# A change to a kernel

A Trainium2 kernel in raw Bass. Each change is traced through the code before it is run; then its result is given, and at the end why.

## The inputs

From the reference program:

~~~python
kernel_name = 'mk_flamingo_gated_d1_seqx_r4_0a0707'
~~~

The reference program's inputs, by name, type and shape:

~~~text
x: float32 [4, 1024, 256]
ctx_768: float32 [4, 154, 192]
mask_BxS2_bk0: bool [4, 154]
g_xattn: float32 [1]
g_ffn: float32 [1]
L0_xattn_W_q: float32 [256, 512]
L0_xattn_W_k: float32 [192, 512]
L0_xattn_W_v: float32 [192, 512]
L0_xattn_W_o: float32 [512, 256]
L0_xattn_b_o: float32 [256]
L0_ffn_gate_w: float32 [32, 256]
L0_ffn_e_bias: float32 [32]
L0_ffn_up_w: float32 [32, 128, 256]
L0_ffn_down_w: float32 [32, 256, 128]
L0_ffn_shared_up_w: float32 [512, 256]
L0_ffn_shared_down_w: float32 [256, 512]
~~~

## The kernel

This version passes the check below. Parts that the changes do not touch are left out, as marked.

~~~python
from contextlib import ExitStack
import concourse.bass as bass
from concourse import mybir
F32 = mybir.dt.float32
BF16 = mybir.dt.bfloat16
I32 = mybir.dt.int32
U32 = mybir.dt.uint32
U8 = mybir.dt.uint8
ALU = mybir.AluOpType
ACT = mybir.ActivationFunctionType
AX_X = mybir.AxisListType.X
P = 128
EPS = 1e-5
BIG = 3.0e38
RSQRT_MAGIC = 1597463007.0
ROUTED_SCALE = 2.5
N_TOK, D = 4096, 256
NB, J = 4, 154
NH, DH, INNER = 8, 64, 512
KC, MC = D // P, INNER // P
NE, NG, GE, TOPG, TOPK = 32, 8, 4, 4, 6
NT = N_TOK // P
TB = 4
NBLK = NT // TB
HJ = NH * J
NCH = -(-HJ // P)
# ... lines 27 to 29 left out
REGION = N_TOK + P
# ... lines 31 to 50 stand in the diff
SEG_END = (12, 20, 28, NT)
DONE = [-(-((TOPK * P * t + NE * (P - 1)) // P) // 2) for t in SEG_END[:-1]]
# ... lines 53 to 56 left out
def flamingo_block(nc, x, ctx_t, mask, g_xattn, g_ffn, w_q, w_k, w_v, w_o, b_o, gate_t, e_bias,
                   w_sh, w_moe, consts, out):
    x_tiles = x.rearrange("(t p) d -> p t d", p=P)
# ... lines 60 to 63 left out
    with ExitStack() as ctx:
        def sb(name, shape, dt):
            return ctx.enter_context(nc.sbuf_tensor(name, shape, dt))
        def sem(name):
            return ctx.enter_context(nc.semaphore(name))
# ... lines 69 to 77 stand in the diff
        down_sh = w_shared[:, 1024:2048].rearrange("p (s n) -> p s n", s=4)
        gate_w = sb("gate_w", [P, KC, NE], F32)
        cst = sb("cst", [P, C_ALL], F32)
        ident = cst[:, C_EYE:C_EYE + P]
        iota_e = cst[:, C_IOTA:C_IOTA + NE]
# ... lines 83 to 89 stand in the diff
        gates = sb("gates", [P, 2], F32)
        tanh_g = sb("tanh_g", [P, 2], F32)
        tri_bf = sb("tri_bf", [P, P], BF16)
        ones_bf = sb("ones_bf", [P, P], BF16)
        pad_row = sb("pad_row", [P, ROW], F32)
        st1 = sb("st1", [P, 4, 6], F32)
        mv1 = sb("mv1", [P, NT, 2], F32)
        rstd1 = sb("rstd1", [P, NT], F32)
# ... lines 98 to 102 left out
        x_n1 = sb("x_n1", [P, 2, D], F32)
        x1t = sb("x1t", [P, KC, P], F32)
        x_n2 = sb("x_n2", [P, 8, ROW], F32)
        mid = sb("mid", [P, 12 * ROW + 2 * 1024], F32)
# ... lines 107 to 110 left out
        h_shared = [h_late, h_odd] * 3 + [h_late, h_late]
# ... lines 112 to 118 stand in the diff
        h_t = att[:, 1536:2048].rearrange("p (r n) -> p r n", r=2)
        x2t = [a.rearrange("p (c n) -> p c n", c=KC) for a in (
# ... lines 121 to 124 left out
        parts_sb = [a.rearrange("p (k d) -> p k d", k=TOPK) for a in (
            big[:, TAIL:TAIL + TOPK * D], big[:, TAIL + TOPK * D:TAIL + 2 * TOPK * D],
            x_n2[:, :, :].rearrange("p t d -> p (t d)")[:, 0:TOPK * D])]
# ... lines 128 to 144 stand in the diff
        sel = sb("sel", [P, TB, NE], BF16)
        run = sb("run", [P, (NSEG + 1) * NE], BF16)
# ... lines 147 to 157 stand in the diff
        pair_w = sb("pair_w", [P, 4, 4, 2], F32)
# ... lines 159 to 180 stand in the diff
        s_const = sem("constants_loaded")
        s_mrow = sem("mask_row_loaded")
        s_sh = sem("shared_weights_loaded")
        s_we = [sem(f"expert_weights_loaded_{i}") for i in range(3)]
        s_clr = sem("buffers_cleared")
# ... lines 186 to 192 stand in the diff
        s_xn1 = sem("normed_1")
# ... lines 194 to 201 left out
        s_rs = sem("sum_inverted")
# ... lines 203 to 208 stand in the diff
        s_x2p = sem("normed_2_t_psum")
# ... lines 210 to 215 left out
        s_dn2 = sem("late_shared_out_psum")
# ... lines 217 to 222 stand in the diff
        s_slot = sem("slots_ready")
# ... lines 224 to 228 left out
        s_tab = sem("tile_table_psum")
        s_end = sem("expert_ends_ready")
        s_row = sem("tile_table_ready")
# ... lines 232 to 244 left out
        s_pl2 = [sem(f"late_parts_loaded_{i}") for i in range(N_LAST)]
# ... lines 246 to 288 stand in the diff
                sp.load(regs[q % 4], end_i[0:1, 4 * q:4 * q + 4])
                for j in range(4):
                    at = sp.snap(regs[q % 4][j], min_val=0, max_val=DUMMY)
                    sp.dma_start(rows[bass.ds(at, P), :], pad_row[:]).then_inc(s_zf, 16)
# ... lines 293 to 314 left out
            for i in range(4):
                sp.wait_ge(s_ys[i], 32 * (N_PAIRS // 4))
            for i in range(N_LAST):
                sp.dma_start(sums[:, i, :, :].rearrange("p k d -> p (k d)"), part_tiles[NT - N_LAST + i]).then_inc(s_pl2[i], 16)
            for t in range(PART_LOAD[100], NT - N_LAST):
                store(t)
# ... lines 321 to 341 stand in the diff
                nc.gpsimd.tensor_tensor(p3, p3, rsum[:, T % 2, :].unsqueeze(2).broadcast_to([P, NH, J]),
                                        ALU.mult).then_inc(s_pn, 1)
# ... lines 344 to 362 left out
        def _(act):
# ... lines 364 to 380 left out
            for g, (kind, b, n) in enumerate(groups):
                if g % 2:
                    continue
                bank = RING_BANKS[g % 7]
                act.wait_ge(s_mp, g + 1)
                if g == FIRST_Q + 1:
# ... lines 387 to 406 stand in the diff
                    act.wait_ge(s_ptp, 3 * T - 6)
# ... lines 408 to 412 left out
# ... lines 413 to 421 stand in the diff
                    act.wait_ge(s_dn, 2 * (i - 1))
                h = h_shared[i][:, s, :]
                A.activation(h, ps[:, s, :], ACT.Relu).then_inc(s_relu, 1)
# ... lines 425 to 436 left out
            def save_x2t(b, j):
                act.wait_ge(s_x2p, 2 * b + j + 1)
                if b == NBLK - 1:
                    act.wait_ge(s_av, NT)
                A.activation(x2t[b][:, :, 256 * j:256 * j + 256].rearrange("p c (t n) -> p c t n", t=2),
                             ps[:, 5 - j, :].rearrange("p (t c n) -> p c t n", t=2, c=KC), ACT.Copy).then_inc(s_x2t, 1)
# ... lines 443 to 458 stand in the diff
# ... lines 459 to 465 left out
# ... lines 466 to 471 stand in the diff
# ... lines 472 to 527 left out
        def _(dve):
# ... lines 529 to 547 left out
            V.tensor_scalar(mask_bf[:].rearrange("p b j -> p (b j)"), mask_u8, -1.0, BIG / DH, ALU.add, ALU.mult).then_inc(s_mask, 1)
# ... lines 549 to 571 stand in the diff
                    continue
                bank = RING_BANKS[g % 7]
                dve.wait_ge(s_mp, g + 1)
# ... lines 575 to 599 stand in the diff
                V.tensor_reduce(nmax[:, T % 2, h:h + n], ps[:, q, 0:n * J].rearrange("p (a j) -> p a j", a=n),
                                op=ALU.max, axis=AX_X, negate=True).then_inc(s_max, 1)
            def invert(T):
                dve.wait_ge(s_exp, 3 * T + 3)
# ... lines 604 to 609 stand in the diff
                dve.drain()
                V.bn_aggr(mv2[:, T % (2 * TB), :], st2[:])
            def norm_out(b):
# ... lines 613 to 619 stand in the diff
                    T = TB * b + i
                    V.tensor_scalar(normed(T)[:, 0:D], x_all[:, T, :], mv[:, i, 0:1], rstd2[:, i:i + 1],
                                    ALU.subtract, ALU.mult).then_inc(s_xn2, 1)
            def add_shared(i, h):
                dve.wait_ge(s_dn, 2 * i + h + 1)
                x2 = x_all[:, TB * i + 2 * h:TB * i + 2 * h + 2, :].rearrange("p t d -> p (t d)")
                V.scalar_tensor_tensor(x2, ps[:, 6 + h, :], tanh_g[:, 1:2], x2, ALU.mult, ALU.add).then_inc(s_acc, 1)
            def add_late(t):
                dve.wait_ge(s_dn2, t - TB * GAP + 1)
                V.scalar_tensor_tensor(x_all[:, t, :], ps[:, 5, t % 2 * D:(t % 2 + 1) * D], tanh_g[:, 1:2], x_all[:, t, :],
# ... lines 630 to 637 stand in the diff
                V.tensor_tensor(biased[:], score[:], bias_e[:].unsqueeze(1).broadcast_to([P, TB, NE]), ALU.add)
# ... lines 639 to 645 left out
# ... lines 646 to 694 stand in the diff
                V.tensor_scalar(total[:], total[:], 1e-20, None, ALU.add)
                dve.drain()
                V.reciprocal(total[:], total[:])
# ... lines 698 to 726 stand in the diff
                    norm_in(T + 2)
# ... lines 728 to 736 stand in the diff
                    router_groups((T - 8) // 4)
                if T % 4 == 1 and T >= 9:
# ... lines 739 to 758 stand in the diff
            dve.drain()
            V.tensor_copy(tiles_c, tiles_i)
# ... lines 761 to 785 stand in the diff
            def pick_rows(q):
                for p in (2 * q, 2 * q + 1):
                    dve.wait_ge(s_ld[p % 6], 32 * (p // 6 + 1))
# ... lines 789 to 795 stand in the diff
                V.tensor_tensor(pick[:], r[:, :, R_W:R_W + 2 * TOPK].rearrange("p a (c k) -> p a c k", c=2),
# ... lines 797 to 853 left out
        def _(pe):
# ... lines 855 to 873 left out
            for g, (kind, b, n) in enumerate(groups):
# ... lines 875 to 901 stand in the diff
            pe.wait_ge(s_mv, saved(1, len(groups) - 1))
# ... lines 903 to 937 left out
            def probs_t(T, g):
# ... lines 939 to 945 left out
                else:
                    pe.wait_ge(s_pt, 3 * T + 1)
                for c in range(4 * g, min(4 * g + 4, NCH)):
# ... lines 949 to 964 stand in the diff
                if j == 1:
                    pe.wait_ge(s_pt, 3 * min(TB * b + 6, NT))
                elif b >= 1:
                    pe.wait_ge(s_rkr, b)
                for i in range(2):
                    T = TB * b + 2 * j + i
                    for c in range(KC):
                        ins = nc.tensor.transpose(ps[:, 5 - j, i * 256 + c * P:i * 256 + (c + 1) * P],
                                                  normed(T)[:, c * P:(c + 1) * P], ident)
# ... lines 974 to 984 stand in the diff
                    pe.wait_ge(s_slot, b)
# ... lines 986 to 992 left out
            def up(i, s):
                if i == 0 and s == 0:
                    pe.wait_ge(s_sh, 16)
                    pe.wait_ge(s_exp, 3 * NT)
                if i == 0 and s == 3:
                    pe.wait_ge(s_pt, 3 * NT)
                if s == 0:
                    pe.wait_ge(s_x2t, 2 * i + 2)
                if i >= 1:
                    pe.wait_ge(s_relu, 4 * i + s - 3)
                for c in range(KC):
                    ins = M(ps[:, s, :], up_sh[:, c, s, :], x2t[i][:, c, :], start=c == 0, stop=c == KC - 1)
                ins.then_inc(s_up, 1)
# ... lines 1006 to 1024 left out
            def down_late(t):
# ... lines 1026 to 1029 left out
                for s in range(4):
# ... lines 1031 to 1055 stand in the diff
                    normed_2_t((T - 7) // 4, 0)
# ... lines 1057 to 1063 stand in the diff
            up(1, 1)
# ... lines 1065 to 1070 stand in the diff
            ranks(7)
            down(1)
            pe.wait_ge(s_slot, NBLK)
# ... lines 1074 to 1079 left out
            M(ps[:, 4, 384:512], cum_tri, tiles_f, start=True, stop=True, skip_group_check=True).then_inc(s_cum, 1)
# ... lines 1081 to 1087 stand in the diff
            for s in range(4):
# ... lines 1089 to 1166 left out
def kernel(x, ctx_768, mask_BxS2_bk0, g_xattn, g_ffn, L0_xattn_W_q, L0_xattn_W_k, L0_xattn_W_v, L0_xattn_W_o,
# ... lines 1168 to 1183 left out
    up, down = np.asarray(L0_ffn_up_w), np.asarray(L0_ffn_down_w)
# ... lines 1185 to 1187 left out
    sdn = np.asarray(L0_ffn_shared_down_w).reshape(D, 4, P).transpose(2, 1, 0).reshape(P, -1)
# ... lines 1189 to 1195 stand in the diff
    consts[:, C_EXP] = np.arange(P) % NE
# ... lines 1197 to 1222 left out
~~~

## The check

Each version is built for the chip and then run in the instruction-level simulator with its race detector on. The run must end, and the outputs must be finite and agree with the reference within bounds. A version can fail by a data race, a semaphore race, a deadlock, NaN or inf, wrong values, a read of memory that it has not written, or a refusal by the build. The simulator fills memory that was never written with NaN and refuses most reads of bytes that still belong to an earlier tile.

## Change 1, to the kernel above

~~~diff
--- before.py
+++ after.py
@@ -31,20 +31,24 @@
 N_TILES = 224
 N_PAIRS = N_TILES // 2
 DUMMY = NE * REGION
-WIN = P + 2 * J + P
-U_SIZE, K_SIZE = NCH * D, MC * NB * J
-K_AT = NB * U_SIZE
-Q_AT = K_AT + K_SIZE
-PROB_AT = Q_AT + MC * P
+WIN = P + J + P
+CHUNK_HEADS = [tuple(h for h in range(NH) if h * J < (c + 1) * P and (h + 1) * J > c * P) for c in range(NCH)]
+CHUNK_AT = [DH * sum(len(CHUNK_HEADS[i]) for i in range(c)) for c in range(NCH + 1)]
+V_GROUPS = ((0, 4), (4, 8), (8, 10))
+V_SIZE = CHUNK_AT[NCH]
+V_AT = NT * D
+K_AT = V_AT + NB * V_SIZE
+PROB_AT = K_AT + MC * NB * J
+Q_AT = PROB_AT + NCH * P
+ATT_AT = Q_AT + MC * P
 TAIL = NE * 512
 RING_BANKS = (0, 1, 2, 3, 4, 5, 7)
-FIRST_Q = 31
-EARLY_1 = 10
-AV = [(m, c) for m in range(MC) for c in range(NCH) if c * P < (2 * m + 2) * J and (c + 1) * P > 2 * m * J]
+FIRST_Q = 15
+HEAD_ORDER = ((0, 0), (1, 1), (0, 1), (1, 2), (2, 2), (3, 3), (2, 3), (3, 4), (4, 4), (5, 6), (4, 5), (5, 7), (4, 6),
+              (6, 7), (7, 8), (6, 8), (7, 9))
 C_EYE, C_IOTA, C_BASE, C_TRI, C_CUM, C_TILE, C_EXP, C_SEG, C_PAD, C_DST = 0, 128, 160, 192, 320, 448, 672, 673, 674, 675
 C_ALL = C_DST + TB * TOPK
 R_ID, R_W, R_TO, R_BASE, ROW = D, D + TOPK, D + 2 * TOPK, D + 3 * TOPK, D + 3 * TOPK + 2
-EARLY_2 = 15
 GAP = 7
 NSEG = 4
 ROW_0 = DUMMY - TOPK * N_TOK
@@ -69,9 +73,11 @@
         ps = ctx.enter_context(nc.psum_tensor("ps", [P, 8, 512], F32))
         x_all = sb("x_all", [P, NT, D], F32)
         big = sb("big", [P, TAIL + 4 * TB * P + TB * ROW + 560], F32)
-        maps_u = [big[:, b * U_SIZE:(b + 1) * U_SIZE].rearrange("p (c n) -> p c n", c=NCH) for b in range(NB)]
-        k_all = big[:, K_AT:Q_AT].rearrange("p (m n) -> p m n", m=MC)
-        q_t = big[:, Q_AT:PROB_AT].rearrange("p (m n) -> p m n", m=MC)
+        x_in = big[:, 0:V_AT].rearrange("p (t d) -> p t d", t=NT)
+        v_all = [big[:, V_AT + b * V_SIZE:V_AT + (b + 1) * V_SIZE] for b in range(NB)]
+        k_all = big[:, K_AT:PROB_AT].rearrange("p (m n) -> p m n", m=MC)
+        q_t = big[:, Q_AT:ATT_AT].rearrange("p (m n) -> p m n", m=MC)
+        att_t = big[:, ATT_AT:ATT_AT + INNER]
         w_exp = big[:, 0:TAIL].rearrange("p (e n) -> p e n", e=NE)
         w_shared = sb("w_shared", [P, 2048], F32)
         up_sh = w_shared[:, 0:1024].rearrange("p (c s n) -> p c s n", c=KC, s=4)
@@ -83,7 +89,7 @@
         base_e = cst[:, C_BASE:C_BASE + NE]
         cum_tri = cst[:, C_CUM:C_CUM + P]
         iota_t = cst[:, C_TILE:C_TILE + N_TILES]
-        exp_p = cst[:, C_EXP:C_EXP + 1]
+        exp_p = cst[:, C_EXP:C_EXP + 2]
         seg_0 = cst[:, C_SEG:C_SEG + 1]
         bias_e = sb("bias_e", [P, NE], F32)
         bias_o = sb("bias_o", [P, D], F32)
@@ -112,7 +118,8 @@
         x_n2b = big[:, TAIL + 4 * TB * P:TAIL + 4 * TB * P + TB * ROW].rearrange("p (t d) -> p t d", t=TB)
         hid_0 = hid[:, 0, :, :].rearrange("p s n -> p (s n)")
         att = sb("att", [P, 3 * NCH * P], F32)
-        prob = [att[:, 0:NCH * P], att[:, NCH * P:2 * NCH * P], big[:, PROB_AT:PROB_AT + NCH * P]]
+        prob = [att[:, 0:NCH * P], att[:, NCH * P:2 * NCH * P], big[:, PROB_AT:Q_AT]]
+        x_n2c = att[:, 0:TB * ROW].rearrange("p (t d) -> p t d", t=TB)
         prob_t = att[:, 2 * NCH * P:3 * NCH * P]
         xt = att[:, 0:1024].rearrange("p (r n) -> p r n", r=2)
         h_tok = att[:, 1024:1536].rearrange("p (r n) -> p r n", r=2)
@@ -128,17 +135,17 @@
         nmax = sb("nmax", [P, 2, NH], F32)
         esum = sb("esum", [P, 2, NH], F32)
         rsum = sb("rsum", [P, 2, NH], F32)
-        exp_l = sb("exp_l", [P, TB, NE], F32)
+        exp_t = sb("exp_t", [P, P], F32)
         score = sb("score", [P, TB, NE], F32)
         biased = sb("biased", [P, TB, NE], F32)
         mx = sb("mx", [P, TB, 16], F32)
         mn = sb("mn", [P, TB, 16], F32)
         grp = sb("grp", [P, 4, TB, NG], F32)
         best = sb("best", [P, TB, 8], F32)
-        best_i = sb("best_i", [P, TB, 8], U32)
-        best_f = sb("best_f", [P, TB, 8], F32)
-        hot_g = sb("hot_g", [P, TB, TOPG, NG], F32)
-        masked = sb("masked", [P, TB, NE], F32)
+        group_2 = sb("group_2", [P, TB, 12], F32)
+        group_r = sb("group_r", [P, TB, 12], F32)
+        masked = sb("masked", [P, TB, NE + 2], F32)
+        masked_r = sb("masked_r", [P, TB, NE + 2], F32)
         hot = sb("hot", [P, TB, TOPK, NE], F32)
         picked = sb("picked", [P, TB, TOPK, NE], F32)
         mask_u8 = picked[:, :, :, :].rearrange("p t k e -> p (t k e)")[:, 0:NB * J // 4].bitcast(U8)
@@ -147,11 +154,10 @@
         live = run[:, NSEG * NE:(NSEG + 1) * NE]
         run_d = sb("run_d", [P, NE], F32)
         total = sb("total", [P, TB], F32)
-        slot_e = sb("slot_e", [P, TB, NE], F32)
-        slot_f = sb("slot_f", [P, TB, TOPK], F32)
+        key = sb("key", [P, TB, NE], F32)
         slots = sb("slots", [P, NT, TOPK], U32)
         weight = sb("weight", [P, TB, TOPK], F32)
-        exp_b = sb("exp_b", [P, N_TILES], F32)
+        tile_key = sb("tile_key", [P, N_TILES], F32)
         to_spill = sb("to_spill", [P, 4], F32)
         is_e = sb("is_e", [P, 4, TOPK], F32)
         pick = sb("pick", [P, 4, 2, TOPK], F32)
@@ -159,22 +165,20 @@
         place = sb("place", [P, 4, 4], U32)
         tiles_i = x_n1[:, 0, :].bitcast(I32)
         tiles_f = x_n1[:, 0, 0:P]
-        row_0 = x_n1[0:1, 0, 0:N_TILES]
         spill = x_n1[:, 1, 0:N_TILES]
         tiles_c = x1t[:, :, :].rearrange("p c n -> p (c n)")
         inside = tiles_c[:, 0:N_TILES]
         skip_m = sb("skip_m", [P, P], F32)
-        exp_m = sb("exp_m", [P, P], F32)
         cum = sb("cum", [P, 1], F32)
         excl = sb("excl", [P, 1], F32)
+        skip = sb("skip", [P, 1], F32)[:]
         row_i = sb("row_i", [1, N_TILES], I32)
         exp_i = sb("exp_i", [1, N_TILES], I32)
         end_i = sb("end_i", [1, NE], I32)
         flat = hid[:, :, :, :].rearrange("p a s n -> p (a s n)")
         wk, wv, wq, wo = [flat[:, i * 1024:(i + 1) * 1024].rearrange("p (c n) -> p c n", c=n)
                           for i, n in enumerate((2, 2, KC, MC))]
-        ctx_s = prob_t[:, 0:2 * NB * J].rearrange("p (c n) -> p c n", c=2)
-        v_pad = mid[:, 0:2 * MC * WIN].rearrange("p (b m w) -> p b m w", b=2, m=MC)
+        ctx_w = mid[:, 0:2 * NB * WIN].rearrange("p (c b w) -> p c b w", c=2, b=NB)
         s_x = [sem(f"x_loaded_{i}") for i in range(4)]
         s_wk = sem("key_value_weights_loaded")
         s_wq = sem("query_output_weights_loaded")
@@ -186,7 +190,8 @@
         s_ready = sem("constants_ready")
         s_tanh = sem("tanh_ready")
         s_mask = sem("mask_row_ready")
-        s_mfix = sem("maps_completed")
+        s_wos = sem("output_weights_scaled")
+        s_xb = sem("output_bias_added")
         s_mp = sem("map_psum")
         s_ma = sem("map_saved_by_act")
         s_mv = sem("map_saved_by_dve")
@@ -203,6 +208,8 @@
         s_pn = sem("prob_ready")
         s_ptp = sem("prob_t_psum")
         s_pt = sem("prob_t")
+        s_hp = sem("heads_out_t_psum")
+        s_at = sem("heads_out_t")
         s_av = sem("attn_out_psum")
         s_x1 = sem("residual_ready")
         s_xn2 = sem("normed_2")
@@ -217,6 +224,7 @@
         s_acc2 = sem("late_shared_added")
         s_lg = sem("logits_psum")
         s_le = sem("logits_exp")
+        s_lt = sem("logits_exp_t_psum")
         s_sel = sem("selection_ready")
         s_rk = sem("rank_psum")
         s_rkr = sem("rank_taken")
@@ -246,43 +254,40 @@
         s_pp = sem("parts_psum")
         s_fin = sem("tile_finished")
         s_st = sem("output_stored")
-        norm_sets = [x_n2[:, 0:TB, :], x_n2[:, TB:2 * TB, :], x_n2b]
+        norm_sets = [x_n2[:, 0:TB, :], x_n2[:, TB:2 * TB, :], x_n2b, x_n2c]
+        def normed_blk(b):
+            return norm_sets[b % 3 if b < NBLK - 1 else 3]
         def normed(t):
-            return norm_sets[t // TB % 3][:, t % TB, :]
-        def normed_blk(b):
-            return norm_sets[b % 3]
+            return normed_blk(t // TB)[:, t % TB, :]
         block = ctx.enter_context(nc.Block())
         def map_groups():
             for b in range(0, NB, 2):
-                for kind in "kv":
-                    for m in range(MC):
-                        yield kind, b // 2, m
+                for m in range(MC):
+                    yield "k", b // 2, m
                 for i in range(2):
-                    for n in range(5):
-                        yield "u", b + i, n
+                    for n in range(len(V_GROUPS)):
+                        yield "v", b + i, n
         groups = list(map_groups())
-        first_of = {}
-        last_of = {}
-        for g, (kind, b, n) in enumerate(groups):
-            first_of.setdefault((kind, b), g)
-            last_of[kind, b] = g
         def saved(eng, g):
             return (g + 2) // 2 if eng == 0 else (g + 1) // 2
         @block.sync
         def _(sp):
-            for dst, src in ((wk, w_k), (ctx_s, ctx_t), (wv, w_v)):
+            for dst, src in ((wk, w_k), (ctx_w[:, :, :, P:P + J], ctx_t.rearrange("p c (b j) -> p c b j", b=NB)), (wv, w_v)):
                 sp.dma_start(dst, src).then_inc(s_wk, 16)
             for dst, src in ((wq, w_q), (wo, w_o)):
                 sp.dma_start(dst, src).then_inc(s_wq, 16)
             for i in range(4):
-                sp.dma_start(x_all[:, 8 * i:8 * i + 8, :], x_tiles[:, 8 * i:8 * i + 8, :]).then_inc(s_x[i], 16)
+                sp.dma_start(x_in[:, 8 * i:8 * i + 8, :], x_tiles[:, 8 * i:8 * i + 8, :]).then_inc(s_x[i], 16)
             sp.dma_start(w_shared[:], w_sh).then_inc(s_sh, 16)
             sp.wait_ge(s_ready, 1)
             sp.dma_start(rows[DUMMY:DUMMY + NE * P, :].rearrange("(t p) d -> p t d", p=P),
                          pad_row[:].unsqueeze(1).broadcast_to([P, NE, ROW])).then_inc(s_zf, 16)
-            for i, (a, b, tiles) in enumerate(((0, EARLY_1, 16), (EARLY_1, EARLY_2, 24), (EARLY_2, NE, 32))):
-                sp.wait_ge(s_av, tiles)
-                sp.dma_start(w_exp[:, a:b, :], w_moe[:, a:b, :]).then_inc(s_we[i], 16)
+            sp.wait_ge(s_xb, 4)
+            for i in range(2):
+                sp.wait_ge(s_xn1, NT // 2 * (i + 1))
+                sp.dma_start(w_exp[:, 8 * i:8 * i + 8, :], w_moe[:, 8 * i:8 * i + 8, :]).then_inc(s_we[i], 16)
+            sp.wait_ge(s_av, NT)
+            sp.dma_start(w_exp[:, 16:NE, :], w_moe[:, 16:NE, :]).then_inc(s_we[2], 16)
             sp.wait_ge(s_end, 1)
             regs = [[sp.alloc_register(f"sp_row_{i}_{j}") for j in range(4)] for i in range(4)]
             for q in range(NE // 4):
@@ -321,21 +326,23 @@
             sp.wait_ge(s_st, 16 * NT)
         @block.gpsimd
         def _(pool):
-            nc.gpsimd.memset(v_pad[:, :, :, :], 0.0)
+            for c in range(2):
+                nc.gpsimd.memset(ctx_w[:, c, :, 0:P], 0.0)
+                nc.gpsimd.memset(ctx_w[:, c, :, P + J:WIN], 0.0)
             for r in range(3):
                 nc.gpsimd.memset(prob[r][:, HJ:NCH * P], 0.0)
             nc.gpsimd.memset(pad_row[:], 0.0)
             for r in range(3):
                 nc.gpsimd.memset(norm_sets[r][:, :, R_BASE:ROW], 0.0)
-            nc.gpsimd.memset(skip_m[:], 0.0)
             nc.gpsimd.memset(run[:], 0.0)
+            nc.gpsimd.memset(group_2[:, :, NG:12], -BIG)
+            nc.gpsimd.memset(masked[:, :, NE:NE + 2], -BIG)
             nc.gpsimd.memset(ones_bf[:], 1.0).then_inc(s_clr, 1)
             pool.wait_ge(s_ready, 1)
-            for b in range(NB):
-                pool.wait_ge((s_ma, s_mv)[first_of["u", b] % 2], saved(first_of["u", b] % 2, first_of["u", b]))
-                nc.gpsimd.tensor_tensor(maps_u[b][:, 0, :], maps_u[b][:, 0, :], bias_o[:], ALU.add)
-                nc.gpsimd.tensor_tensor(maps_u[b][0:J - P, 1, :], maps_u[b][0:J - P, 1, :], bias_o[0:J - P, :],
-                                        ALU.add).then_inc(s_mfix, 1)
+            for i in range(4):
+                pool.wait_ge(s_x[i], 16)
+                nc.gpsimd.tensor_tensor(x_all[:, 8 * i:8 * i + 8, :], x_in[:, 8 * i:8 * i + 8, :],
+                                        bias_o[:].unsqueeze(1).broadcast_to([P, 8, D]), ALU.add).then_inc(s_xb, 1)
             def normalise(T):
                 pool.wait_ge(s_rs, T + 1)
                 p3 = prob[T % 3][:, 0:HJ].rearrange("p (h j) -> p h j", h=NH)
@@ -387,20 +394,15 @@
                     save_x1t(0)
                 if g == FIRST_Q + 3:
                     save_q(0)
+                if g == 8:
+                    act.wait_ge(s_wq, 32)
+                    A.activation(wo, wo, ACT.Copy, scale=tanh_g[:, 0:1]).then_inc(s_wos, 1)
                 if kind == "k":
                     A.activation(k_all[:, n, 2 * b * J:2 * (b + 1) * J], ps[:, bank, 0:2 * J], ACT.Copy,
                                  scale=DH ** -0.5).then_inc(s_ma, 1)
-                elif kind == "u":
-                    A.activation(maps_u[b][:, 2 * n:2 * n + 2, :].rearrange("p c n -> p (c n)"), ps[:, bank, :],
-                                 ACT.Copy, scale=tanh_g[:, 0:1]).then_inc(s_ma, 1)
                 else:
-                    if b == 1:
-                        act.wait_ge(s_mp, last_of["u", 1] + 1)
-                    for i in range(2):
-                        r = slice(i * DH, (i + 1) * DH)
-                        src = ps[r, bank, 0:2 * J].rearrange("p (b j) -> p b j", b=2)
-                        ins = A.activation(v_pad[r, :, n, P + i * J:P + (i + 1) * J], src, ACT.Copy)
-                    ins.then_inc(s_ma, 1)
+                    at, end = [CHUNK_AT[c] for c in V_GROUPS[n]]
+                    A.activation(v_all[b][:, at:end], ps[:, bank, 0:end - at], ACT.Copy).then_inc(s_ma, 1)
             def exps(T, q):
                 act.wait_ge(s_max, 3 * T + q + 1)
                 if q == 0 and T >= 3:
@@ -413,9 +415,12 @@
             def save_prob_t(T, g):
                 act.wait_ge(s_ptp, 3 * T + g + 1)
                 if g == 0 and T >= 1:
-                    act.wait_ge(s_av, T)
+                    act.wait_ge(s_hp, T)
                 n = 256 if g == 2 else 512
                 A.activation(prob_t[:, 512 * g:512 * g + n], ps[:, 3 + g % 2, 0:n], ACT.Copy).then_inc(s_pt, 1)
+            def save_heads(T):
+                act.wait_ge(s_hp, T + 1)
+                A.activation(att_t, ps[:, 7, :], ACT.Copy).then_inc(s_at, 1)
             def hidden(i, s):
                 act.wait_ge(s_up, 4 * i + s + 1)
                 if s == 0 and i >= 2:
@@ -443,16 +448,18 @@
             def logits_exp(b):
                 act.wait_ge(s_lg, b + 1)
                 if b >= 1:
-                    act.wait_ge(s_sel, b)
-                A.activation(exp_l[:, :, :].rearrange("p t e -> p (t e)"), ps[:, 5, 0:P], ACT.Exp, scale=-1.0).then_inc(s_le, 1)
-            for T in range(NT + 2):
+                    act.wait_ge(s_lt, b)
+                A.activation(exp_t[:], ps[:, 5, 0:P], ACT.Exp, scale=-1.0).then_inc(s_le, 1)
+            for T in range(NT + 3):
+                if T >= 3:
+                    save_heads(T - 3)
                 if T + 1 < NT:
                     save_x1t(T + 1)
-                if T >= 2:
+                if 2 <= T < NT + 2:
                     save_prob_t(T - 2, 0)
                 if T < NT:
                     exps(T, 0)
-                if T >= 2:
+                if 2 <= T < NT + 2:
                     save_prob_t(T - 2, 1)
                     save_prob_t(T - 2, 2)
                 if T < NT:
@@ -466,6 +473,7 @@
                 if T % 4 == 3 and T >= 7:
                     save_x2t((T - 7) // 4, 0)
                     save_x2t((T - 7) // 4, 1)
+            act.wait_ge(s_av, NT)
             for s in range(4):
                 hidden(0, s)
             save_x2t(7, 0)
@@ -549,23 +557,22 @@
             V.tensor_copy(tri_bf[:], cst[:, C_TRI:C_TRI + P])
             V.tensor_scalar(bias_o[:], bias_o[:], tanh_g[:, 0:1], None, ALU.mult)
             dve.wait_ge(s_clr, 1)
-            V.memset(pad_row[:, R_BASE:R_BASE + 1], 1.0)
-            V.tensor_copy(exp_m[:], exp_p.broadcast_to([P, P])).then_inc(s_ready, 1)
+            V.memset(pad_row[:, R_BASE:R_BASE + 1], 1.0).then_inc(s_ready, 1)
             def stats(t):
                 dve.wait_ge(s_x[t // 8], 16)
                 for i in range(2):
-                    V.bn_stats(st1[:, t % 4 + i, :], x_all[:, t + i, :])
+                    V.bn_stats(st1[:, t % 4 + i, :], x_in[:, t + i, :])
                 dve.drain()
                 for i in range(2):
                     V.bn_aggr(mv1[:, t + i, :], st1[:, t % 4 + i, :])
-            def norm_in_scale(t):
-                dve.drain()
-                n = slice(t, t + NT // 2)
+            def norm_in_scale(a, b):
+                dve.drain()
+                n = slice(a, b)
                 newton(mv1[:, n, 1], rstd1[:, n], nwt[:, 0, n], nwt[:, 1, n], nwt[:, 2, n])
             def norm_in(T):
                 if T >= 2:
                     dve.wait_ge(s_x1p, T - 1)
-                V.tensor_scalar(x_n1[:, T % 2, :], x_all[:, T, :], mv1[:, T, 0:1], rstd1[:, T:T + 1],
+                V.tensor_scalar(x_n1[:, T % 2, :], x_in[:, T, :], mv1[:, T, 0:1], rstd1[:, T:T + 1],
                                 ALU.subtract, ALU.mult).then_inc(s_xn1, 1)
             for g, (kind, b, n) in enumerate(groups):
                 if g % 2 == 0:
@@ -575,25 +582,15 @@
                 if kind == "k":
                     V.tensor_scalar(k_all[:, n, 2 * b * J:2 * (b + 1) * J], ps[:, bank, 0:2 * J], DH ** -0.5, None,
                                     ALU.mult).then_inc(s_mv, 1)
-                elif kind == "u":
-                    V.tensor_scalar(maps_u[b][:, 2 * n:2 * n + 2, :].rearrange("p c n -> p (c n)"), ps[:, bank, :],
-                                    tanh_g[:, 0:1], None, ALU.mult).then_inc(s_mv, 1)
                 else:
-                    if b == 1:
-                        dve.wait_ge(s_mp, last_of["u", 1] + 1)
-                    for i in range(2):
-                        r = slice(i * DH, (i + 1) * DH)
-                        src = ps[r, bank, 0:2 * J].rearrange("p (b j) -> p b j", b=2)
-                        ins = V.tensor_copy(v_pad[r, :, n, P + i * J:P + (i + 1) * J], src)
-                    ins.then_inc(s_mv, 1)
-                if g >= 7:
-                    stats(g - 7)
-                if g == 21:
-                    norm_in_scale(0)
+                    at, end = [CHUNK_AT[c] for c in V_GROUPS[n]]
+                    V.tensor_copy(v_all[b][:, at:end], ps[:, bank, 0:end - at]).then_inc(s_mv, 1)
+                if g == 7:
+                    for t in range(0, 8, 2):
+                        stats(t)
+                    norm_in_scale(0, 8)
                     norm_in(0)
                     norm_in(1)
-            stats(NT - 2)
-            norm_in_scale(NT // 2)
             def maxima(T, q):
                 dve.wait_ge(s_sc, 3 * T + q + 1)
                 h, n = BANK_0[q], BANK_H[q]
@@ -604,6 +601,7 @@
                 V.reciprocal(rsum[:, T % 2, :], esum[:, T % 2, :]).then_inc(s_rs, 1)
             def residual(T):
                 dve.wait_ge(s_av, T + 1)
+                dve.wait_ge(s_xb, T // 8 + 1)
                 V.tensor_tensor(x_all[:, T, :], ps[:, 7, 0:D], x_all[:, T, :], ALU.add).then_inc(s_x1, 1)
                 dve.drain()
                 V.bn_stats(st2[:], x_all[:, T, :])
@@ -613,7 +611,7 @@
                 dve.drain()
                 mv = mv2[:, b % 2 * TB:(b % 2 + 1) * TB, :]
                 newton(mv[:, :, 1], rstd2[:], nwt[:, 0, 0:TB], nwt[:, 1, 0:TB], nwt[:, 2, 0:TB])
-                if b >= 3:
+                if 3 <= b < NBLK - 1:
                     dve.wait_ge(s_x2p, 2 * (b - 2))
                     dve.wait_ge(s_sca[b % 3], 16 * 24 * (b // 3))
                 for i in range(TB):
@@ -630,8 +628,8 @@
                                        ALU.mult, ALU.add).then_inc(s_acc2, 1)
             first, other, low, chosen = [grp[:, i, :, :] for i in range(4)]
             def router_groups(b):
-                dve.wait_ge(s_le, b + 1)
-                V.tensor_scalar(score[:], exp_l[:], 1.0, None, ALU.add)
+                dve.wait_ge(s_lt, b + 1)
+                V.tensor_scalar(score[:].rearrange("p t e -> p (t e)"), ps[:, 5, 0:P], 1.0, None, ALU.add)
                 dve.drain()
                 V.reciprocal(score[:], score[:])
                 dve.drain()
@@ -646,49 +644,62 @@
                 dve.drain()
                 V.tensor_tensor(other, other, low, ALU.max)
                 dve.drain()
-                V.tensor_tensor(first, first, other, ALU.add)
-                dve.drain()
+                V.tensor_tensor(group_2[:, :, 0:NG], first, other, ALU.add)
+                dve.drain()
+            def router_select(b):
                 for i in range(TB):
-                    V.max(best[:, i, :], first[:, i, :])
+                    V.max(best[:, i, :], group_2[:, i, :])
+                dve.drain()
+                V.memset(best[:, :, TOPG:8], -BIG)
                 dve.drain()
                 for i in range(TB):
-                    V.max_index(best_i[:, i, :], best[:, i, :], first[:, i, :])
-                dve.drain()
-                V.tensor_copy(best_f[:], best_i[:])
-                dve.drain()
-                V.tensor_tensor(hot_g[:], iota_e[:, 0:NG].unsqueeze(1).unsqueeze(1).broadcast_to([P, TB, TOPG, NG]),
-                                best_f[:, :, 0:TOPG].unsqueeze(3).broadcast_to([P, TB, TOPG, NG]), ALU.is_equal)
-                dve.drain()
-                V.tensor_reduce(chosen, hot_g[:].rearrange("p t k g -> p t g k"), op=ALU.max, axis=AX_X)
-                dve.drain()
-                V.tensor_tensor(masked[:].rearrange("p t (g e) -> p t g e", g=NG),
+                    V.match_replace(group_r[:, i, :], best[:, i, :], group_2[:, i, :], -2.0e38)
+                dve.drain()
+                V.tensor_tensor(chosen, group_r[:, :, 0:NG], group_2[:, :, 0:NG], ALU.not_equal)
+                dve.drain()
+                V.tensor_tensor(masked[:, :, 0:NE].rearrange("p t (g e) -> p t g e", g=NG),
                                 biased[:].rearrange("p t (g e) -> p t g e", g=NG),
                                 chosen.unsqueeze(3).broadcast_to([P, TB, NG, GE]), ALU.mult)
                 dve.drain()
-                V.tensor_scalar(masked[:], masked[:], 0.0, None, ALU.add)
-                dve.drain()
-            def router_select(b):
+                V.tensor_scalar(masked[:, :, 0:NE], masked[:, :, 0:NE], 0.0, None, ALU.add)
+                dve.drain()
                 for i in range(TB):
                     V.max(best[:, i, :], masked[:, i, :])
                 dve.drain()
+                V.memset(best[:, :, TOPK:8], -BIG)
+                dve.drain()
                 for i in range(TB):
-                    V.max_index(best_i[:, i, :], best[:, i, :], masked[:, i, :])
-                dve.drain()
-                V.tensor_copy(best_f[:], best_i[:])
-                dve.drain()
-                V.tensor_tensor(hot[:], iota_e.unsqueeze(1).unsqueeze(1).broadcast_to([P, TB, TOPK, NE]),
-                                best_f[:, :, 0:TOPK].unsqueeze(3).broadcast_to([P, TB, TOPK, NE]), ALU.is_equal)
-                dve.drain()
-                V.tensor_copy(normed_blk(b)[:, :, R_ID:R_ID + TOPK], best_f[:, :, 0:TOPK])
-                V.tensor_reduce(sel[:], hot[:].rearrange("p t k e -> p t e k"), op=ALU.max, axis=AX_X).then_inc(s_sel, 1)
+                    V.match_replace(masked_r[:, i, :], best[:, i, :], masked[:, i, :], -2.0e38)
+                dve.drain()
+                V.tensor_tensor(sel[:], masked_r[:, :, 0:NE], masked[:, :, 0:NE], ALU.not_equal).then_inc(s_sel, 1)
+            def router_slots(b):
+                dve.wait_ge(s_rk, b + 1)
+                V.tensor_tensor(key[:], ps[:, 5, 0:P].rearrange("p (t e) -> p t e", t=TB),
+                                base_e.unsqueeze(1).broadcast_to([P, TB, NE]), ALU.add).then_inc(s_rkr, 1)
+                V.tensor_reduce(run_d[:], sel[:].rearrange("p t e -> p e t"), op=ALU.add, axis=AX_X)
+                dve.drain()
+                V.tensor_tensor(key[:], key[:], sel[:], ALU.mult)
+                V.tensor_tensor(live, live, run_d[:], ALU.add)
+                dve.drain()
+                for i in range(TB):
+                    V.max(best[:, i, :], key[:, i, :])
+                dve.drain()
+                V.tensor_copy(normed_blk(b)[:, :, R_ID:R_ID + TOPK], best[:, :, 0:TOPK])
+                V.tensor_scalar(slots[:, TB * b:TB * b + TB, :], best[:, :, 0:TOPK], -1.0, None, ALU.add)
+                if TB * (b + 1) in SEG_END[:-1]:
+                    seg = SEG_END.index(TB * (b + 1)) + 1
+                    V.tensor_copy(run[:, seg * NE:(seg + 1) * NE], live)
+                V.tensor_tensor(hot[:], key[:].unsqueeze(2).broadcast_to([P, TB, TOPK, NE]),
+                                best[:, :, 0:TOPK].unsqueeze(3).broadcast_to([P, TB, TOPK, NE]), ALU.is_equal)
+                dve.drain()
+                V.tensor_tensor(picked[:], hot[:], score[:].unsqueeze(2).broadcast_to([P, TB, TOPK, NE]), ALU.mult)
+                dve.drain()
             def router_weights(b):
                 r = normed_blk(b)
                 w = weight[:]
+                V.tensor_reduce(w, picked[:], op=ALU.add, axis=AX_X)
                 V.tensor_scalar(r[:, :, R_TO:R_TO + TOPK], cst[:, C_DST:C_DST + TB * TOPK].rearrange("p (t k) -> p t k", t=TB),
                                 float(TB * b * P * TOPK), None, ALU.add)
-                V.tensor_tensor(picked[:], hot[:], score[:].unsqueeze(2).broadcast_to([P, TB, TOPK, NE]), ALU.mult)
-                dve.drain()
-                V.tensor_reduce(w, picked[:], op=ALU.add, axis=AX_X)
                 dve.drain()
                 V.tensor_reduce(total[:], w, op=ALU.add, axis=AX_X)
                 dve.drain()
@@ -698,29 +709,9 @@
                 dve.drain()
                 V.tensor_scalar(total[:], total[:], tanh_g[:, 1:2], ROUTED_SCALE, ALU.mult, ALU.mult)
                 dve.drain()
-                V.tensor_tensor(r[:, :, R_W:R_W + TOPK], w, total[:].unsqueeze(2).broadcast_to([P, TB, TOPK]), ALU.mult)
-                dve.drain()
-            def rank_taken(b):
-                dve.wait_ge(s_rk, b + 1)
-                V.tensor_tensor(slot_e[:], ps[:, 5, 0:P].rearrange("p (t e) -> p t e", t=TB),
-                                base_e.unsqueeze(1).broadcast_to([P, TB, NE]), ALU.add).then_inc(s_rkr, 1)
-            def router_slots(b):
-                V.tensor_reduce(run_d[:], sel[:].rearrange("p t e -> p e t"), op=ALU.add, axis=AX_X)
-                dve.drain()
-                V.tensor_tensor(live, live, run_d[:], ALU.add)
-                V.tensor_tensor(picked[:], hot[:], slot_e[:].unsqueeze(2).broadcast_to([P, TB, TOPK, NE]), ALU.mult)
-                dve.drain()
-                if TB * (b + 1) in SEG_END[:-1]:
-                    seg = SEG_END.index(TB * (b + 1)) + 1
-                    V.tensor_copy(run[:, seg * NE:(seg + 1) * NE], live)
-                V.tensor_reduce(slot_f[:], picked[:], op=ALU.add, axis=AX_X)
-                dve.drain()
-                V.tensor_copy(slots[:, TB * b:TB * b + TB, :], slot_f[:]).then_inc(s_slot, 1)
-            for T in range(NT + 2):
-                if T >= 3:
-                    residual(T - 3)
-                if T % 4 == 2 and T >= 10:
-                    rank_taken((T - 10) // 4)
+                V.tensor_tensor(r[:, :, R_W:R_W + TOPK], w, total[:].unsqueeze(2).broadcast_to([P, TB, TOPK]),
+                                ALU.mult).then_inc(s_slot, 1)
+            for T in range(NT + 3):
                 if T < NT:
                     maxima(T, 0)
                 if T + 2 < NT:
@@ -728,9 +719,18 @@
                 if T < NT:
                     maxima(T, 1)
                     maxima(T, 2)
+                if T < 6:
+                    stats(8 + 4 * T)
+                    stats(10 + 4 * T)
+                if T == 2:
+                    norm_in_scale(8, 20)
+                if T == 5:
+                    norm_in_scale(20, NT)
+                if T >= 3:
+                    residual(T - 3)
                 if T % 4 == 2 and T >= 10:
+                    router_slots((T - 10) // 4)
                     router_weights((T - 10) // 4)
-                    router_slots((T - 10) // 4)
                 if T % 4 == 3 and T >= 7:
                     norm_out((T - 7) // 4)
                 if T % 4 == 0 and T >= 8:
@@ -739,20 +739,16 @@
                     router_select((T - 9) // 4)
                 if T < NT:
                     invert(T)
-            residual(NT - 1)
-            rank_taken(6)
+            V.memset(x_n2c[:, :, R_BASE:ROW], 0.0)
             norm_out(7)
-            router_weights(6)
-            router_slots(6)
             router_groups(7)
             router_select(7)
             add_shared(0, 0)
             add_shared(0, 1)
+            router_slots(7)
             router_weights(7)
-            rank_taken(7)
-            router_slots(7)
             dve.wait_ge(s_cnt, 1)
-            V.tensor_tensor(end_i[:], ps[0:1, 4, 256:256 + NE], base_e[0:1, :], ALU.add).then_inc(s_end, 1)
+            V.scalar_tensor_tensor(end_i[:], ps[0:1, 4, 256:256 + NE], -1.0, base_e[0:1, :], ALU.add, ALU.add).then_inc(s_end, 1)
             V.tensor_scalar(tiles_i, ps[:, 4, 0:256], float(P - 1), None, ALU.add)
             dve.drain()
             V.tensor_scalar(tiles_i, tiles_i, 7, None, ALU.logical_shift_right)
@@ -761,25 +757,25 @@
             dve.drain()
             V.tensor_tensor(tiles_f, tiles_c[:, 0:P], tiles_c[:, P:2 * P], ALU.subtract).then_inc(s_til, 1)
             V.tensor_scalar(spill, iota_t, float(P), cst[:, C_PAD:C_PAD + 1], ALU.mult, ALU.add)
+            dve.drain()
+            V.tensor_scalar(tile_key[:], spill, float(ROW_0 + 1 - TOPK * N_TOK), None, ALU.add)
             add_shared(1, 0)
             add_shared(1, 1)
             dve.wait_ge(s_cum, 1)
             V.tensor_copy(cum[:], ps[:, 4, 384:385])
             dve.drain()
             V.tensor_tensor(excl[:], cum[:], tiles_f[:, 0:1], ALU.subtract)
-            V.tensor_tensor(skip_m[:, 0:1], tiles_c[:, 0:1], cum[:], ALU.subtract)
+            V.tensor_tensor(skip, tiles_c[:, 0:1], cum[:], ALU.subtract)
             dve.drain()
-            V.tensor_scalar(skip_m[:, 0:1], skip_m[:, 0:1], float(P), seg_0, ALU.mult, ALU.add)
+            V.tensor_scalar(skip_m[:], skip.broadcast_to([P, P]), float(P), seg_0, ALU.mult, ALU.add)
             V.tensor_scalar(inside, iota_t, excl[:], None, ALU.is_ge)
             dve.drain()
             V.scalar_tensor_tensor(inside, iota_t, cum[:], inside, ALU.is_lt, ALU.mult).then_inc(s_pst, 1)
-            V.tensor_scalar(row_0, iota_t[0:1, :], float(P), float(ROW_0), ALU.mult, ALU.add)
+            dve.wait_ge(s_tab, 1)
+            V.tensor_tensor(tile_key[:], tile_key[:], ps[:, 5, 0:N_TILES], ALU.add)
+            V.tensor_copy(exp_i[:], ps[0:1, 5, 256:256 + N_TILES])
             dve.drain()
-            dve.wait_ge(s_tab, 1)
-            V.tensor_copy(exp_b[:], ps[:, 5, 256:256 + N_TILES])
-            V.tensor_tensor(row_i[:], row_0, ps[0:1, 5, 0:N_TILES], ALU.add)
-            dve.drain()
-            V.tensor_copy(exp_i[:], exp_b[0:1, :]).then_inc(s_row, 1)
+            V.tensor_scalar(row_i[:], tile_key[0:1, :], -1.0, None, ALU.add).then_inc(s_row, 1)
             for i in range(2, GAP):
                 add_shared(i, 0)
                 add_shared(i, 1)
@@ -789,7 +785,7 @@
                     if q >= 4:
                         dve.wait_ge(s_ys[p % 4], 32 * ((p - 8) // 4 + 1))
                 r = ring[:, 2 * q % 6:2 * q % 6 + 2, :, :].rearrange("p a j d -> p (a j) d")
-                V.tensor_tensor(is_e[:], r[:, :, R_ID:R_ID + TOPK], exp_b[:, 4 * q:4 * q + 4].unsqueeze(2).broadcast_to([P, 4, TOPK]),
+                V.tensor_tensor(is_e[:], r[:, :, R_ID:R_ID + TOPK], tile_key[:, 4 * q:4 * q + 4].unsqueeze(2).broadcast_to([P, 4, TOPK]),
                                 ALU.is_equal)
                 V.tensor_tensor(to_spill[:], r[:, :, R_BASE], spill[:, 4 * q:4 * q + 4], ALU.mult)
                 dve.drain()
@@ -875,27 +871,24 @@
                 bank = RING_BANKS[g % 7]
                 if g >= 7:
                     pe.wait_ge((s_ma, s_mv)[(g - 7) % 2], saved((g - 7) % 2, g - 7))
-                if kind in "kv":
-                    w = wk if kind == "k" else wv
+                if kind == "k":
                     for c in range(2):
-                        ins = M(ps[:, bank, 0:2 * J], w[:, c, n * P:(n + 1) * P], ctx_s[:, c, 2 * b * J:2 * (b + 1) * J],
+                        ins = M(ps[:, bank, 0:2 * J], wk[:, c, n * P:(n + 1) * P], ctx_w[:, c, 2 * b:2 * b + 2, P:P + J],
                                 start=c == 0, stop=c == 1)
                 else:
-                    if g == first_of["u", 0]:
-                        pe.wait_ge(s_wq, 32)
-                    if n == 0:
-                        pe.wait_ge(s_ma, saved(0, last_of["v", b // 2]))
-                        pe.wait_ge(s_mv, saved(1, last_of["v", b // 2]))
-                    for c in (2 * n, 2 * n + 1):
-                        pairs = [m for m, ch in AV if ch == c]
-                        for m in pairs:
-                            at = P + c * P - 2 * m * J
-                            ins = M(ps[:, bank, c % 2 * D:(c % 2 + 1) * D], v_pad[:, b % 2, m, at:at + P], wo[:, m, :],
-                                    start=m == pairs[0], stop=m == pairs[-1], skip_group_check=True)
+                    base = CHUNK_AT[V_GROUPS[n][0]]
+                    for ch in range(*V_GROUPS[n]):
+                        for i, h in enumerate(CHUNK_HEADS[ch]):
+                            at = CHUNK_AT[ch] - base + i * DH
+                            win = P + ch * P - h * J
+                            for c in range(2):
+                                ins = M(ps[:, bank, at:at + DH], ctx_w[:, c, b, win:win + P], wv[:, c, h * DH:(h + 1) * DH],
+                                        start=c == 0, stop=c == 1, skip_group_check=True)
                 ins.then_inc(s_mp, 1)
                 if g == FIRST_Q:
                     normed_1_t(0)
                 if g == FIRST_Q + 2:
+                    pe.wait_ge(s_wq, 32)
                     queries(0)
             normed_1_t(1)
             pe.wait_ge(s_ma, saved(0, len(groups) - 1))
@@ -949,16 +942,25 @@
                     ins = nc.tensor.transpose(ps[:, (3, 4, 3)[g], c % 4 * P:(c % 4 + 1) * P],
                                               prob[T % 3][:, c * P:(c + 1) * P], ident)
                 ins.then_inc(s_ptp, 1)
-            def attn_out(T):
+            def heads_out(T):
                 b = T // (NT // NB)
-                if T % (NT // NB) == 0:
-                    pe.wait_ge(s_mfix, b + 1)
                 if T >= 1:
                     pe.wait_ge(s_x1, T)
-                for c in range(NCH):
-                    if c % 4 == 0:
-                        pe.wait_ge(s_pt, 3 * T + c // 4 + 1)
-                    ins = M(ps[:, 7, 0:D], prob_t[:, c * P:(c + 1) * P], maps_u[b][:, c, :], start=c == 0, stop=c == NCH - 1)
+                for i, (h, c) in enumerate(HEAD_ORDER):
+                    if i in (0, 7, 13):
+                        pe.wait_ge(s_pt, 3 * T + (0, 7, 13).index(i) + 1)
+                    at = CHUNK_AT[c] + CHUNK_HEADS[c].index(h) * DH
+                    ins = M(ps[h % 2 * DH:(h % 2 + 1) * DH, 7, h // 2 * P:(h // 2 + 1) * P], v_all[b][:, at:at + DH],
+                            prob_t[:, c * P:(c + 1) * P], start=c * P <= h * J, stop=(c + 1) * P >= (h + 1) * J,
+                            skip_group_check=True)
+                ins.then_inc(s_hp, 1)
+            def attn_out(T):
+                pe.wait_ge(s_at, T + 1)
+                if T == 0:
+                    pe.wait_ge(s_wos, 1)
+                for m in range(MC):
+                    ins = M(ps[:, 7, 0:D], att_t[:, m * P:(m + 1) * P], wo[:, m, :], start=m == 0, stop=m == MC - 1,
+                            skip_group_check=True)
                 ins.then_inc(s_av, 1)
             def normed_2_t(b, j):
                 pe.wait_ge(s_xn2, TB * b + 2 * j + 2)
@@ -974,11 +976,14 @@
                 ins.then_inc(s_x2p, 1)
             def logits(b):
                 pe.wait_ge(s_x2t, 2 * b + 2)
-                for i in range(TB):
-                    for c in range(KC):
-                        ins = M(ps[:, 5, i * NE:(i + 1) * NE], x2t[b][:, c, i * P:(i + 1) * P], gate_w[:, c, :],
+                for c in range(KC):
+                    for i in range(TB):
+                        ins = M(ps[i * NE:(i + 1) * NE, 5, 0:P], gate_w[:, c, :], x2t[b][:, c, i * P:(i + 1) * P],
                                 start=c == 0, stop=c == KC - 1, skip_group_check=True)
                 ins.then_inc(s_lg, 1)
+            def logits_t(b):
+                pe.wait_ge(s_le, b + 1)
+                nc.tensor.transpose(ps[:, 5, 0:P], exp_t[:], ident).then_inc(s_lt, 1)
             def ranks(b):
                 pe.wait_ge(s_sel, b + 1)
                 if b >= 1:
@@ -1031,25 +1036,31 @@
                     ins = M(ps[:, 5, t % 2 * D:(t % 2 + 1) * D], h_late[:, s, t % TB * P:(t % TB + 1) * P], down_sh[:, s, :],
                             start=s == 0, stop=s == 3, skip_group_check=True)
                 ins.then_inc(s_dn2, 1)
-            for T in range(NT + 2):
+            for T in range(NT + 3):
                 if T < NT:
                     scores_0(T)
                 elif T == NT + 1:
                     for s in range(3):
                         up(0, s)
-                if T >= 2:
+                elif T == NT + 2:
+                    up(0, 3)
+                if 2 <= T < NT + 2:
                     probs_t(T - 2, 0)
                 if T < NT:
                     scores_1(T)
+                if T >= 3:
+                    attn_out(T - 3)
                 if T + 1 < NT:
                     queries(T + 1)
-                if T >= 2:
+                if 2 <= T < NT + 2:
                     probs_t(T - 2, 1)
                     probs_t(T - 2, 2)
                 if T % 4 == 0 and T >= 8:
                     logits((T - 8) // 4)
-                if T >= 2:
-                    attn_out(T - 2)
+                if 2 <= T < NT + 2:
+                    heads_out(T - 2)
+                if T % 4 == 0 and T >= 8:
+                    logits_t((T - 8) // 4)
                 if T + 2 < NT:
                     normed_1_t(T + 2)
                 if T % 4 == 3 and T >= 7:
@@ -1057,7 +1068,6 @@
                     normed_2_t((T - 7) // 4, 1)
                 if T % 4 == 1 and T >= 9:
                     ranks((T - 9) // 4)
-            up(0, 3)
             normed_2_t(7, 0)
             up(1, 0)
             normed_2_t(7, 1)
@@ -1065,6 +1075,7 @@
             logits(7)
             up(1, 2)
             up(1, 3)
+            logits_t(7)
             down(0)
             for s in range(4):
                 up(2, s)
@@ -1081,7 +1092,7 @@
             down(2)
             pe.wait_ge(s_pst, 1)
             M(ps[:, 5, 0:N_TILES], skip_m[:], inside, start=True, stop=True, skip_group_check=True)
-            M(ps[:, 5, 256:256 + N_TILES], exp_m[:], inside, start=True, stop=True, skip_group_check=True).then_inc(s_tab, 1)
+            M(ps[0:2, 5, 256:256 + N_TILES], exp_p, inside, start=True, stop=True, skip_group_check=True).then_inc(s_tab, 1)
             for s in range(4):
                 up(4, s)
             down(3)
@@ -1189,7 +1200,7 @@
     consts = np.zeros((P, C_ALL), f32)
     consts[:, C_EYE:C_EYE + P] = np.eye(P)
     consts[:, C_IOTA:C_IOTA + NE] = np.arange(NE)
-    consts[:, C_BASE:C_BASE + NE] = np.arange(NE) * REGION
+    consts[:, C_BASE:C_BASE + NE] = np.arange(NE) * REGION + 1
     consts[:, C_TRI:C_TRI + P] = np.triu(np.ones((P, P)), 1)
     consts[:, C_CUM:C_CUM + P] = np.triu(np.ones((P, P)))
     consts[:, C_TILE:C_TILE + N_TILES] = np.arange(N_TILES)
~~~

### Trace

1. Hunks in order.
- Constants: WIN, CHUNK_HEADS, CHUNK_AT, V_GROUPS, HEAD_ORDER and a new `big` layout; FIRST_Q 31→15; EARLY_1/2 gone.
- Buffers: `x_in`, `v_all`, `att_t` in `big`; `x_n2c` in `att`; `ctx_w` in `mid`; `exp_p` two columns; router tiles replaced.
- Semaphores: s_wos, s_xb, s_hp, s_at, s_lt added; s_mfix removed.
- SP: x goes to `x_in`; expert weights load in three new pieces.
- Pool: pads of `ctx_w`, bias added into `x_all`.
- ACT: scales `wo`, saves V and heads; logits_exp writes `exp_t`.
- DVE: stats spread over the loop, router by match_replace, slots as keys, tile_key.
- PE: V maps by window, heads_out/attn_out on bank 7, logits transposed in bank 5, two-row exp_p matmul.
- Host: base_e gains 1.

2. `big` layout. V_SIZE = 17·64 = 1088. V_AT 8192, K_AT 12544, PROB_AT 15008, Q_AT 16288, ATT_AT 16800, end 17312. TAIL is 16384, so q_t and att_t reach 928 floats past TAIL; x_n2b starts at 18432 and is clear. Who else uses TAIL..TAIL+928? parts_sb does, late. The h_late and x2t definitions are left out. `act.wait_ge(s_av, NT)` now stands before `hidden(0, s)`, which orders any hidden write there after the last q_t and att_t reads. An x2t placed there cannot be settled from the printed lines.

3. Expert weights. Experts 0–7 cover floats 0:4096, x_in tiles 0–15. `sp.wait_ge(s_xb, 4)` covers every pool read, and s_xn1 ≥ 16 covers norm_in(0..15), with stats earlier on DVE. Experts 8–15 wait 32. Experts 16–31 (8192:16384) wait s_av = 32, after all V, K and prob[2] reads. Every old reader has finished.

4. V windows. The extremes of `win = P + ch * P - h * J` are (4,4): 24 and (4,6): 280, ending at 408 of WIN = 410. Groups are 448, 448 and 192 columns, within a bank. Groups within a bank are sequential, each complete before the next start, so clearing bits harms nothing. The pads come from pool memsets ending in s_clr. V group g=4 reads pads on PE, and `if g >= 7` gives no wait for g=4..6. Is there an ordering? DVE waits s_clr, but PE's opening lines before the group loop are left out. Printed lines neither show nor exclude a wait there. This stays the weakest point.

5. HEAD_ORDER. Even heads use partitions 0–63, odd 64–127. Even sequence: 0,0,2,2,4,4,4,6,6; odd: 1,1,3,3,5,5,7,7. The PSUM page of the Trainium skill says first_mm clears a bank on the quadrants written, so only same-parity overlap would hurt, and there is none. Flags: (0,0) start; (0,1) 128≤0 false, stop 256≥154; (4,5) neither, 768≥770 false; (4,6) stop 896≥770; (7,9) stop 1280≥1232. Waits at i=0,7,13 precede chunks 0–3, 4–7, 8–9: entry 13 is (6,7), entry 14 needs 8. Counts fit.

6. Bank 7 and att_t. Iteration T: attn_out(T−3) waits s_at T−2, from save_heads at the head of ACT's iteration, which waits heads_out(T−3) of PE's T−1. heads_out(T−2) waits s_x1 T−2, so residual(T−3) has read. Residual follows maxima(T), whose scores are already issued. T=0: heads_out skips s_x1; T=34: attn_out(31) is last. prob_t overwrite waits s_hp T. att_t overwrite waits the next heads_out, issued behind attn_out; the TensorE page states matmuls complete in program order. `wo` is scaled at g=8 after s_wq 32, and s_wos gates attn_out(0). No cycle appears here.

7. Statistics. Even and odd conditions: DVE g=7, ACT g=8, 16 and 18 are all visited out of 20. Tiles 0–7 are scaled before the loop. Tiles 8–19 have stats at T=0..2 and scaling at T=2, first use T=6. Tiles 20–31 have stats through T=5 and first use at T=18. The residual waits s_xb T//8+1, so x plus bias is present.

8. Logits. Four 32-partition outputs go to separate quadrants, c outer; each quadrant has its own bits. The transpose waits s_le, ACT overwrites exp_t after s_lt, DVE reads after s_lt, and ranks wait s_sel. normed_2_t(b+1) waits s_rkr. At the end logits_t(7) stands after up(1,3) and before up(2). ACT's late order is left out; an exp after x2t 7 and before hidden(2) gives no cycle.

9. Router. group_2 has four −BIG pads matching best[4:8]; masked has two matching best[6:8]; hence exactly 4 and 6 replacements. Ties replace first occurrences. match_replace and not_equal act on SBUF fp32. Within each router function drains separate each DVE writer and reader. Keys are below 2^24 (about 135169), unselected ones 0, so equality is exact. `slots` is key−1. s_slot rides the last weight write, after drains that cover slots, R_ID and R_TO.

10. x_n2c. 1104 floats cover prob[0]; the memset and norm_out(7) follow residual(31), so all transposes are done. xt and h_tok overlap it later; expert rows depend on scattered rows, whose load waits are left out. R_BASE columns are zeroed before use.

11. Tile table. skip_m is now filled in every column, so ps[:, 5, 0:224] has the sum on all partitions. tile_key = iota·128 + C_PAD + ROW_0 + 1 − TOPK·N_TOK + tab, which with C_PAD as spill base plus partition is the row key; row_i subtracts 1. end_i subtracts the same 1. exp_p's second column is finite and its row unused; each tensor_tensor has one PSUM input. A drain precedes row_i. Pad rows hold 0 in their R_ID fields and match no key.

12. Weighing. Arithmetic, bank order, flags and counts agree everywhere they are printed. The riskiest access is PE's read of ctx_w pads in groups 4–6; no printed line closes it, and if the left-out PE opening lacks a clear wait, a data race is met first. The second is step 2's overlap, closed for h by `act.wait_ge(s_av, NT)`. Since no fault is established on printed lines, the forecast is a narrow pass, with a data race as the alternative.

Verdict before the run: it passes the check (chance of passing: 57 in 100).

### Result

The version passed the check. It also gave the right result on a Trainium2 chip.

## Why change 1 passed

A near version produced NaN or inf:

~~~text
NonfiniteError: masked_r has 3072 nonfinite elements, 18.75%
~~~

From that version to this one:

~~~diff
--- before.py
+++ after.py
@@ -654,5 +654,5 @@
                 dve.drain()
                 for i in range(TB):
-                    V.match_replace(group_r[:, i, :], best[:, i, :], group_2[:, i, :], -2.0)
+                    V.match_replace(group_r[:, i, :], best[:, i, :], group_2[:, i, :], -2.0e38)
                 dve.drain()
                 V.tensor_tensor(chosen, group_r[:, :, 0:NG], group_2[:, :, 0:NG], ALU.not_equal)
@@ -670,5 +670,5 @@
                 dve.drain()
                 for i in range(TB):
-                    V.match_replace(masked_r[:, i, :], best[:, i, :], masked[:, i, :], 2.0 * BIG)
+                    V.match_replace(masked_r[:, i, :], best[:, i, :], masked[:, i, :], -2.0e38)
                 dve.drain()
                 V.tensor_tensor(sel[:], masked_r[:, :, 0:NE], masked[:, :, 0:NE], ALU.not_equal).then_inc(s_sel, 1)
~~~

The place where the near version broke is the value that `V.match_replace` writes in `router_select`. It has to differ from the score that it replaces, so that `ALU.not_equal` marks the pick, and it has to be finite in fp32. The line that keeps this right is `V.match_replace(masked_r[:, i, :], best[:, i, :], masked[:, i, :], -2.0e38)`.

The near version passed `2.0 * BIG` there. With `BIG = 3.0e38` that is 6.0e38, above the fp32 maximum of about 3.40e38. The Trainium skill's page on DVE scalar operands says an instruction immediate is fp32, so the value becomes inf.

The message fits by count: 3072 of 18.75% is 16384 elements, which is 128 x 4 x 32, the slice `masked_r[:, :, 0:NE]`; 3072 is 128 x 4 x 6, six picks per token. The two pads of each row lie in columns 32 and 33, outside that slice. The likely reader is therefore the `not_equal` that follows.

-2.0e38 is finite and differs from the pads' `-BIG`. That an inf in the slice `masked_r[:, :, 0:NE]` fails the check when the slice is read comes from the message and its count. The near version on a chip: not run.

The trace in hindsight. The forecast was right. Step 9 came nearest to the cause: it counted the `-BIG` pads and the 4 and 6 picks, and the message's 3072 agrees with the 6, but it never tested the value being written against the fp32 range.

Step 9's "Ties replace first occurrences" is a guess that no page or printed line backs. Steps 2, 4, 8, 10 and 11 leaned on left-out lines: `x2t`, PE's opening, ACT's late order, the load waits and `C_PAD`.

The pass settles, for the simulator, the doubt over the `ctx_w` pads in groups 4 to 6 and the overlap past `TAIL`. The chip's right result proves no ordering.

To carry over. Where a change marks picks with `match_replace` and compares afterwards, compute the replacement constant against the fp32 maximum as well as against the values it must differ from.
